# A change to a kernel

A Trainium2 kernel in raw Bass. Each change is traced through the code before it is run; then its result is given, and at the end why.

## The inputs

From the reference program:

~~~python
kernel_name = 'mk_decoder_postln_d1_seqx_r8_08af9e'
~~~

The reference program's inputs, by name, type and shape:

~~~text
x: float32 [2, 256, 512]
ctx_4096: float32 [2, 512, 512]
L0_attn_A_log: float32 [512, 16]
L0_attn_D: float32 [512]
L0_attn_x_proj_w: float32 [48, 512]
L0_attn_dt_proj_w: float32 [512, 16]
L0_attn_dt_proj_b: float32 [512]
L0_xattn_Wq: float32 [512, 4096]
L0_xattn_Wk: float32 [512, 1024]
L0_xattn_Wv: float32 [512, 1024]
L0_xattn_Wo: float32 [4096, 512]
L0_xattn_q_norm_w: float32 [128]
L0_xattn_k_norm_w: float32 [128]
L0_ffn_W_gate: float32 [512, 8]
L0_ffn_b_gate: float32 [8]
L0_ffn_W_e: float32 [8, 512, 512]
L0_ffn_b_e: float32 [8, 512]
~~~

## The kernel

This version passes the check below. Parts that the changes do not touch are left out, as marked.

~~~python
import concourse.bass as bass
from concourse import mybir
from contextlib import ExitStack
fp32 = mybir.dt.float32
fp16 = mybir.dt.float16
u32 = mybir.dt.uint32
ALU = mybir.AluOpType
ACT = mybir.ActivationFunctionType
AX = mybir.AxisListType
P = 128
NB, SX, SC, DM = 2, 256, 512, 512
NT = NB * SX
TT = NT // P
CT = NB * SC // P
HC = DM // P
NS, DTR = 16, 16
NCH = 4
NPC = NS // NCH
KVH, HD, GRP = 8, 128, 4
KX = SX
KL = SC + SX
KT = KL // P
SLOTS = GRP * TT
NE = 8
RMS_EPS, LN_EPS = 1e-6, 1e-5
PIECES = 8 + CT + 8
PC_K, PC_V = 0, 12
PC_C = (8, 16)
SLOT_LD = 4
def decoder_layer(nc, xT, pieces, wx, wdt, dtb, alog, dskip, qnw, knw, wa, wb,
                  wg, bg, be, scratch, out):
    ctx = ExitStack()
    with ctx:
        def sb(name, shape, dt=fp32):
            return ctx.enter_context(nc.sbuf_tensor(name, shape, dt))
        def sem(name):
            return ctx.enter_context(nc.semaphore(name))
        class Arena:
            def __init__(self, name, kbytes):
                self.t, self.at, self.size = sb(name, [P, kbytes * 256]), 0, kbytes * 256
            def view(self, words, dt=fp32):
                v = self.t[:, self.at:self.at + words]
                self.at += words
                assert self.at <= self.size, (self.at, self.size)
                return v if dt == fp32 else v.bitcast(dt)
            def again(self):
                self.at = 0
# ... lines 48 to 70 left out
        wg_s = sb("wg_s", [P, HC, NE])
        bg_s = sb("bg_s", [P, NE])
        iot = sb("iot", [P, NE])
        RA = Arena("RA", 48)
# ... lines 75 to 83 left out
        RB = Arena("RB", 84)
# ... lines 85 to 88 left out
        W = [RB.view(NPC * SX) for _ in range(NCH)]
# ... lines 90 to 96 left out
        HW = HC * SX
# ... lines 98 to 111 left out
        x2T = RB.view(HC * NT).rearrange("p (c t) -> p c t", c=HC)
# ... lines 113 to 115 left out
        def pb(name, banks):
            return ctx.enter_context(nc.psum_tensor(name, [P, banks * 512], fp32))
        PS = [pb("PS0", 2), pb("PS1", 2)]
        PTT, PO, PG = pb("PTT", 2), pb("PO", 1), pb("PG", 1)
# ... lines 120 to 125 left out
        q0b = [PO[:, :], PTT[:, 0:512], PTT[:, 512:1024], PG[:, :]]
        fbank = [PS[0][:, 0:512], PS[0][:, 512:1024], PS[1][:, 0:512], PS[1][:, 512:1024]]
        S = {n: sem(n) for n in (
# ... lines 129 to 142 left out
        N_SMALL = 8
        block = ctx.enter_context(nc.Block())
        def bc_chunk(b, c):
            for dst, row in ((Bb, 0), (Cb, NS)):
                src = scratch[row + c * NPC:row + (c + 1) * NPC, b * SX:(b + 1) * SX]
                nc.sync.dma_start(dst[:, c * NPC:(c + 1) * NPC, :], src.partition_broadcast(P)).then_inc(bc_ld[c], 16)
        @block.sync
        def _(sp):
            for c in range(HC):
                sp.dma_start(xT_s[:, c, :], xT[c * P:(c + 1) * P, :]).then_inc(x_ld[c], 16)
            def piece(i, k):
                sp.dma_start(stg[k], pieces[i * SLOT_LD + k, :, :]).then_inc(pc_ld[k], 16)
            for k in range(SLOT_LD):
                piece(0, k)
            def refill(i):
                for k in range(SLOT_LD):
                    sp.wait_ge(S["split_v"] if k < 2 else S["split_p"], 2 * i - 1 + k % 2)
                    piece(i, k)
            refill(1)
            sp.wait_ge(S["xp_sb"], 1)
            sp.dma_start(scratch, xp_s[DTR:DTR + 2 * NS, :]).then_inc(S["bc_out"], 16)
            refill(2)
            sp.wait_ge(S["bc_out"], 16)
            for c in range(NCH - 1):
                bc_chunk(0, c)
            refill(3)
            bc_chunk(0, NCH - 1)
            with sp.Fori(4, PIECES // SLOT_LD) as i:
                refill(i)
            for c in range(NCH):
                sp.wait_ge(S["g_ready"], HC * NCH - NCH + c + 1)
                bc_chunk(1, c)
            sp.wait_ge(S["r_ev"], NB * HC + 1)
            sp.dma_start(wA_f, wa[0]).then_inc(S["a_ld"], 16)
            sp.dma_start(wB_f, wb[0]).then_inc(S["b_ld"], 16)
            sp.wait_ge(S["kv_mm"], 4 * (CT + TT))
            sp.dma_start(be_s, be.partition_broadcast(P)).then_inc(S["ld_be"], 16)
            with sp.Fori(1, KVH + NE // 2) as i:
                sp.wait_ge(S["a_split"], i)
                sp.dma_start(wA_f, wa[i]).then_inc(S["a_ld"], 16)
                sp.wait_ge(S["b_split"], i)
                sp.dma_start(wB_f, wb[i]).then_inc(S["b_ld"], 16)
            for t in range(TT):
                sp.wait_ge(S["ln_x"], 2 * TT + t + 1)
                sp.dma_start(out[t], x1[:, t, :]).then_inc(S["o_dma"], 16)
            sp.wait_ge(S["o_dma"], 16 * TT)
        @block.gpsimd
        def _(pool):
# ... lines 191 to 198 left out
            def waited():
                pool.sem_inc(S["pool_waited"], 1)
            def hi_lo(src, hi, lo, s_hi, n, s_lo):
                pool.tensor_scalar(hi, src, 1.0, 1.0, ALU.mult, ALU.mult).then_inc(s_hi, 1)
                pool.wait_ge(s_hi, n + 1)
                pool.tensor_tensor(lo, src, hi, ALU.subtract).then_inc(s_lo, 1)
            def split(i):
                for k in (2, 3):
                    pool.wait_ge(pc_ld[k], 16 * i + 16)
                    hi_lo(stg[k], pc[0][:, i * SLOT_LD + k, :], pc[1][:, i * SLOT_LD + k, :],
                          S["split_hi_p"], 2 * i + k - 2, S["split_p"])
            def rk_of(j):
                pool.wait_ge(S["k_sq"], 2 * j + 2)
                waited()
                pool.tensor_scalar(rk[:, :], ssk[:, :], 1.0 / HD, RMS_EPS, ALU.mult, ALU.add).then_inc(S["rk_tmp"], 1)
                pool.wait_ge(S["rk_tmp"], j + 1)
                pool.tensor_tensor(rk[:, :], rk[:, :], half[:, :], ALU.pow).then_inc(S["k_r"], 1)
            def scan_step(b, i, first=False):
                j = i + HC * b
                pool.tensor_tensor(u_s, dt_s[:, j, :], xT_s[:, i, b * SX:(b + 1) * SX], ALU.mult)\
                    .then_inc(S["u_ready"], 1)
                for c in range(NCH):
                    pool.wait_ge(bc_ld[c], 32 * (b + 1))
                    if c == 0:
                        pool.wait_ge(S["u_ready"], j + 1)
                    if c % 2:
                        pool.wait_ge(S["y_mm"], 2 * j + c // 2 + 1)
                    elif not first:
                        pool.wait_ge(S["pair_added_v"] if c else S["pair_added_p"], j)
                    ub = u_s.unsqueeze(1).broadcast_to([P, NPC, SX])
                    pool.tensor_tensor(W[c].rearrange("p (n t) -> p n t", n=NPC), Bb[:, c * NPC:(c + 1) * NPC, :],
                                       ub, ALU.mult).then_inc(S["dBx_ready"], 1)
                pool.wait_ge(S["g_ready"], NCH * j + 2)
                pool.tensor_tensor(W[1], W[1], W[0], ALU.add).then_inc(S["pair_added_p"], 1)
                if first:
                    split(4)
                    split(5)
                rk_of(j)
            def w_piece(s, i, c, free=None):
                if free:
                    pool.wait_ge(*free)
                f, w, ld, h, sp_ = ((wA_f, wA, "a_ld", "a_hi", "a_split"), (wB_f, wB, "b_ld", "b_hi", "b_split"))[s]
                if c == 0:
                    pool.wait_ge(S[ld], 16 * i + 16)
                    waited()
                pool.tensor_scalar(w[0][:, c, :], f[:, c, :], 1.0, 1.0, ALU.mult, ALU.mult).then_inc(S[h], 1)
                pool.wait_ge(S[h], 4 * i + c + 1)
                last = pool.tensor_tensor(w[1][:, c, :], f[:, c, :], w[0][:, c, :], ALU.subtract)
                if c == HC - 1:
                    last.then_inc(S[sp_], 1)
            def ln_rstd(m):
                h = 2 * (m % 2)
                pool.wait_ge(S["ln_mv"], 2 * (m + 1))
                pool.tensor_scalar(rstd[:, h:h + 2], mv[:, h:h + 2, 1], LN_EPS, 1.0, ALU.add, ALU.mult)\
                    .then_inc(S["ln_eps"], 1)
                pool.wait_ge(S["ln_eps"], m + 1)
                pool.tensor_tensor(rstd[:, h:h + 2], rstd[:, h:h + 2], half[:, 0:2], ALU.pow).then_inc(S["ln_rstd"], 1)
            for i in range(4):
                split(i)
            pool.wait_ge(S["dt_ready"], 1)
            scan_step(0, 0, first=True)
# ... lines 260 to 266 left out
            rk_of(CT)
            pool.wait_ge(S["y_mm"], 2 * NB * HC + 2)
            for c in range(HC):
                w_piece(0, 0, c)
            with pool.Fori(CT + 1, CT + TT) as j:
                rk_of(j)
            def cq_of(n):
                h = n[1]
                pool.wait_ge(S["ss_read"], 4 * n[0] + h + 1)
                pool.tensor_tensor(cq[:, h, :], ssq[:, h, :], half[:, 0:TT], ALU.pow).then_inc(S["cq_done"], 1)
            for h in range(GRP - 1):
                cq_of((0, h))
            def slot(g, s, first=False, last=False):
                n = SLOTS * g + s
                if not (first and s == 0):
                    pool.wait_ge(S["rl_done"], n)
                    k = (s - 1) % SLOTS
                    waited()
                    pool.tensor_scalar(Pb[(s - 1) % 4], Pb[(s - 1) % 4], rl[:, k:k + 1], 1.0, ALU.mult, ALU.mult)\
                        .then_inc(S["norm_done"], 1)
                if last:
                    return
                if s == 0:
                    if not first:
                        pool.wait_ge(S["exp_done"], n)
                    cq_of((g, 3))
                if s in (1, 3, 5, 7):
                    w_piece(0, g + 1, s // 2, (S["q_mm"], 4 * g + 4) if s == 1 else None)
                if s in (8, 10, 12, 14):
                    w_piece(1, g, s // 2 - 4, (S["wo_mm"], 4 * g) if s == 8 and not first else None)
            def body(g, first=False, final=False):
                for s in range(SLOTS):
                    slot(g, s, first)
                    if not final and s in (10, 12, 14):
                        cq_of((g + 1, s // 2 - 5))
            body(0, first=True)
            with pool.Fori(1, KVH - 1) as g:
                body(g)
# ... lines 305 to 307 left out
            ln_rstd(3)
            pool.wait_ge(S["wo_mm"], 4 * KVH)
            for c in range(HC):
                w_piece(1, KVH, c)
# ... lines 312 to 319 left out
        def _(act):
# ... lines 321 to 357 left out
            def k_square(j, blk):
                act.wait_ge(S["kv_mm"], 4 * j + blk + 1)
                act.wait_ge(S["k_tr"], 2 * j + blk + 1)
                for h in range(4):
                    last = act.activation(kn[blk][:, h * HD:(h + 1) * HD], kvp[blk][:, h * HD:(h + 1) * HD], ACT.Square,
                                          accum_out=ssk[:, 4 * blk + h:4 * blk + h + 1])
                last.then_inc(S["k_sq"], 1)
            def k_high(j, blk, dst):
                act.wait_ge(S["k_tr"], 2 * j + blk + 3)
                act.activation(dst, ktp[blk].rearrange("p (h t) -> p h t", h=4), ACT.Copy, scale=qkw[:, 0:1])\
                    .then_inc(S["k_hi"], 1)
            def v_high(j, blk, dst):
                act.wait_ge(S["kv_mm"], 4 * j + 2 + blk + 1)
                act.activation(dst, kvp[2 + blk], ACT.Copy).then_inc(S["v_hi"], 1)
            act.wait_ge(S["qkw_ready"], 2)
            act.wait_ge(S["dt_ready"], 1)
            def y_evac(b, i):
                act.wait_ge(S["y_mm"], 2 * (i + HC * b) + 4)
                act.activation(x1[:, 2 * b:2 * b + 2, bass.ts(i, P)], yp, ACT.Copy).then_inc(S["r_ev"], 1)
            def ctx_k_high(b, i):
                j = i + HC * b
                for k in range(2):
                    k_high(j, k, kTc[0][:, 4 * k:4 * k + 4, bass.ts(j, P)])
            def scan_step(b, i, former):
                j = i + HC * b
                vd = [Vc[0][:, j, 512 * k:512 * k + 512] for k in range(2)]
                exps((j, i), 0)
                exps((j, i), 1)
                if former:
                    y_evac(*former)
                    ctx_k_high(*former)
                act.activation(xd[:, :], xT_s[:, i, b * SX:(b + 1) * SX], ACT.Copy, scale=dsk_s[:, bass.ds(i, 1)])\
                    .then_inc(S["xd_ready"], 1)
                k_square(j, 0)
                exps((j, i), 2)
                k_square(j, 1)
                exps((j, i), 3)
                v_high(j, 0, vd[0])
                v_high(j, 1, vd[1])
# ... lines 397 to 413 left out
            def kv_high(t):
                j = t + CT
                for blk in range(2):
                    k_square(j, blk)
                for blk in range(2):
                    v_high(j, blk, Vx[0][:, t, 512 * blk:512 * blk + 512])
                    k_high(j, blk, kTx[0][:, 4 * blk:4 * blk + 4, bass.ts(t, P)])
# ... lines 421 to 425 left out
            def q_evac(g, h, bank=PG, first=False):
                n = 4 * g + h
                act.wait_ge(S["q_mm"], n + 1)
                act.activation(q[0][:, h, :], bank[:, :], ACT.Copy).then_inc(S["q_hi"], 1)
                if not (first and h == 0):
                    act.wait_ge(S["ss_mm"], n)
                act.activation(sqq, bank[:, :], ACT.Square).then_inc(S["q_sq"], 1)
            def slot(g, s, first=False, final=False):
                n = SLOTS * g + s
                if not (first and s < 2):
                    act.wait_ge(S["t_done"], n - 1)
                    if not (first and s < 4):
                        act.wait_ge(S["pv_done"], n - 3)
                    act.activation(pt[s % 2][0], PTT[:, 0:KL].rearrange("p (k n) -> p k n", k=KT), ACT.Copy)\
                        .then_inc(S["pt_hi"], 1)
                act.wait_ge(S["negb_done"], n + 1)
                if not (first and s < 4):
                    act.wait_ge(S["t_done"], n - 3)
                h, t = s // 4, s % 4
                act.activation(Pb[s % 4], PS[s % 2][:, 0:KL], ACT.Exp, scale=cq[:, h, t:t + 1],
                               bias=negb[:, s:s + 1], accum_out=lsum[:, s:s + 1]).then_inc(S["exp_done"], 1)
                if s % 4 == 2 and not (first and s == 2):
                    h = (s // 4 - 1) % 4
                    act.wait_ge(S["pv_done"], n - 2)
                    if s > 2 and not first:
                        act.wait_ge(S["wo_mm"], 4 * g)
                    act.activation(oT[0][:, h, :], PO[:, :], ACT.Copy).then_inc(S["o_hi"], 1)
                if not final and s in (9, 11, 13, 15):
                    q_evac(g + 1, (s - 9) // 2)
            act.wait_ge(S["kv_mm"], 4 * (CT + TT))
            for h in range(GRP):
                q_evac(0, h, q0b[h], first=True)
# ... lines 458 to 464 left out
            for s in range(3):
# ... lines 466 to 471 left out
                else:
                    act.wait_ge(S["pv_done"], n - 2)
                    act.activation(oT[0][:, 3, :], PO[:, :], ACT.Copy).then_inc(S["o_hi"], 1)
            xT_high(2, True)
            xT_high(3, True)
            def relu(ep, u, t, first=False):
                J = 8 * ep + 4 * u + t
                act.wait_ge(S["z_done"], J + 1)
                if not (first and u == 0 and t < 2):
                    act.wait_ge(S["acc_done"], J - 1)
                act.activation(rb[t % 2], zb[t % 2], ACT.Relu, scale=wsel[:, t, bass.ds(2 * ep + u, 1)])\
                    .then_inc(S["relu_done"], 1)
# ... lines 484 to 492 left out
        def _(dve):
            def split(i, k):
                dve.wait_ge(pc_ld[k], 16 * i + 16)
                dve.tensor_copy(pc[0][:, i * SLOT_LD + k, :], stg[k]).then_inc(S["split_hi_v"], 1)
                dve.wait_ge(S["split_hi_v"], 2 * i + k + 1)
                dve.tensor_tensor(pc[1][:, i * SLOT_LD + k, :], stg[k], pc[0][:, i * SLOT_LD + k, :], ALU.subtract)\
                    .then_inc(S["split_v"], 1)
# ... lines 500 to 502 left out
            def splits(i):
                split(i, 0)
                split(i, 1)
            splits(0)
            splits(1)
            dve.wait_ge(S["A_exp"], 1)
            dve.tensor_scalar(A_s[:, :], A_s[:, :], -1.0, None, ALU.mult).then_inc(S["A_ready"], 1)
            def sp_error(b):
                dve.wait_ge(S["sp_exp"], b + 1)
                dve.tensor_scalar(sp_u[b], sp_e[b], 1.0, None, ALU.add).then_inc(S["sp_v"], 1)
                dve.wait_ge(S["sp_v"], b + 1)
                dve.scalar_tensor_tensor(sp_u[b], sp_u[b], -1.0, sp_e[b], ALU.add, ALU.subtract).then_inc(S["sp_diff"], 1)
            def sp_positive(b):
                for c in range(HC):
                    dve.tensor_scalar(dt_s[:, HC * b + c, :], dtp[b][c], dtb_s[:, c:c + 1], 0.0, ALU.add, ALU.max)\
                        .then_inc(S["sp_max"], 1)
            def sp_sum(b):
                e, l, u = sp_e[b], sp_l[b], sp_u[b]
                d = flat(dt_s[:, HC * b:HC * b + HC, :])
                dve.wait_ge(S["sp_inv"], b + 1)
                dve.tensor_tensor(u, u, e, ALU.mult).then_inc(S["sp_v"], 1)
                dve.wait_ge(S["sp_v"], NB + 2 * b + 1)
                dve.tensor_tensor(l, l, u, ALU.subtract).then_inc(S["sp_v"], 1)
                dve.wait_ge(S["sp_v"], NB + 2 * b + 2)
                dve.wait_ge(S["sp_max"], HC * (b + 1))
                dve.tensor_tensor(d, d, l, ALU.add).then_inc(S["dt_ready"], 1)
            sp_error(0)
            dve.wait_ge(S["sp_exp"], 1)
            sp_positive(0)
            sp_error(1)
            splits(2)
            sp_sum(0)
            dve.wait_ge(S["dt_ready"], 1)
            for k in range(2):
                z = dA[k].rearrange("p (n t) -> p n t", n=NPC)[:, :, 0:1]
                dve.memset(z, 0.0).then_inc(S["zero_ready"], 1)
            dve.sem_inc(S["h_ready"], 2)
            sp_positive(1)
            splits(3)
            def k_norm(j, blk):
                dve.wait_ge(S["k_r"], j + 1)
                dve.tensor_tensor(kn[blk].rearrange("p (h d) -> p h d", h=4), kvp[blk].rearrange("p (h d) -> p h d", h=4),
                                  rk[:, 4 * blk:4 * blk + 4].unsqueeze(2).broadcast_to([P, 4, HD]), ALU.mult).then_inc(S["k_n"], 1)
            def k_low(j, blk, hi, lo):
                dve.wait_ge(S["k_hi"], 2 * j + blk + 1)
                dve.scalar_tensor_tensor(lo, ktp[blk].rearrange("p (h t) -> p h t", h=4), qkw[:, 0:1], hi,
                                         ALU.mult, ALU.subtract).then_inc(S["k_lo"], 1)
            def v_low(j, blk, hi, lo):
                dve.wait_ge(S["v_hi"], 2 * j + blk + 1)
                dve.tensor_tensor(lo, kvp[2 + blk], hi, ALU.subtract).then_inc(S["v_lo"], 1)
            def ctx_k_low(b, i, blk):
                j = i + HC * b
                k_low(j, blk, *[kTc[w][:, 4 * blk:4 * blk + 4, bass.ts(j, P)] for w in range(2)])
            def scan_step(b, i, former):
                j = i + HC * b
                vd = [[Vc[w][:, j, 512 * k:512 * k + 512] for w in range(2)] for k in range(2)]
                def scan(c):
                    dve.wait_ge(S["dA_ready"], NCH * j + c + 1)
                    dve.wait_ge(S["dBx_ready"], NCH * j + c + 1)
                    dve.tensor_tensor_scan(W[c], dA[c % 2], W[c], 0.0, ALU.mult, ALU.add).then_inc(S["h_ready"], 1)
                    dve.wait_ge(S["h_ready"], NCH * j + c + 3)
                    dve.tensor_tensor(W[c], W[c], Cb[:, c * NPC:(c + 1) * NPC, :].rearrange("p n t -> p (n t)"),
                                      ALU.mult).then_inc(S["g_ready"], 1)
                scan(0)
                scan(1)
                if former:
                    ctx_k_low(*former, 0)
                else:
                    sp_sum(1)
                scan(2)
                if former:
                    ctx_k_low(*former, 1)
                else:
                    splits(4)
                scan(3)
                dve.wait_ge(S["g_ready"], NCH * j + NCH)
                dve.tensor_tensor(W[3], W[3], W[2], ALU.add).then_inc(S["pair_added_v"], 1)
                if not former:
                    splits(5)
                k_norm(j, 0)
                k_norm(j, 1)
                v_low(j, 0, *vd[0])
                v_low(j, 1, *vd[1])
            scan_step(0, 0, None)
            with dve.Fori(1, HC) as i:
                scan_step(0, i, (0, i - 1))
            def stats(m):
                for t in range(2):
                    dve.bn_stats(lnst[:, m % 2 * 2 + t, :], x1[:, m % 2 * 2 + t, :]).then_inc(S["ln_st"], 1)
                for t in range(2):
                    dve.wait_ge(S["ln_st"], 2 * m + t + 1)
                    dve.bn_aggr(mv[:, m % 2 * 2 + t, :], lnst[:, m % 2 * 2 + t, :]).then_inc(S["ln_mv"], 1)
            def apply_norm(m):
                dve.wait_ge(S["ln_mv"], 2 * m + 2)
                dve.wait_ge(S["ln_rstd"], m + 1)
                for t in range(m % 2 * 2, m % 2 * 2 + 2):
                    dve.tensor_scalar(x1[:, t, :], x1[:, t, :], mv[:, t, 0:1], rstd[:, t:t + 1],
                                      ALU.subtract, ALU.mult).then_inc(S["ln_x"], 1)
            def xT_low(m):
                for c in range(2):
                    bank = xtb[m % 2][c].rearrange("p (c t) -> p c t", c=2)
                    part = (slice(None), slice(2 * c, 2 * c + 2), slice(m % 2 * SX, (m % 2 + 1) * SX))
                    dve.wait_ge(S["xT_hi"], 2 * m + c + 1)
                    dve.tensor_tensor(xh[1][part], bank, xh[0][part], ALU.subtract).then_inc(S["xT_lo"], 1)
            def kv_low(t):
                j = t + CT
                k_norm(j, 0)
                k_norm(j, 1)
                for blk in range(2):
                    v_low(j, blk, *[Vx[w][:, t, 512 * blk:512 * blk + 512] for w in range(2)])
                    k_low(j, blk, *[kTx[w][:, 4 * blk:4 * blk + 4, bass.ts(t, P)] for w in range(2)])
# ... lines 614 to 629 left out
            def q_low(g, h, bank=PG):
                dve.wait_ge(S["q_hi"], 4 * g + h + 1)
                dve.wait_ge(S["q_sq"], 4 * g + h + 1)
                dve.tensor_tensor(q[1][:, h, :], bank[:, :], q[0][:, h, :], ALU.subtract).then_inc(S["q_lo"], 1)
            def ss_evac(g, h, bank=PG):
                dve.wait_ge(S["ss_mm"], 4 * g + h + 1)
                dve.tensor_scalar(ssq[:, h, :], bank[:, 0:TT], HD * RMS_EPS, None, ALU.add).then_inc(S["ss_read"], 1)
            def pt_low(n, s):
                dve.wait_ge(S["pt_hi"], n - 1)
                dve.tensor_tensor(pt[s % 2][1], PTT[:, 0:KL].rearrange("p (k n) -> p k n", k=KT), pt[s % 2][0],
                                  ALU.subtract).then_inc(S["pt_lo"], 1)
            def o_low(n, h):
                dve.wait_ge(S["o_hi"], n)
                dve.tensor_tensor(oT[1][:, h, :], PO[:, :], oT[0][:, h, :], ALU.subtract).then_inc(S["o_lo"], 1)
            def wo_add(g, t, bank=PG):
                dve.wait_ge(S["wo_mm"], 4 * g + t + 1)
                dve.tensor_tensor(x1[:, t, :], x1[:, t, :], bank[:, :], ALU.add).then_inc(S["wo_add"], 1)
            def recip(n, s):
                dve.wait_ge(S["exp_done"], n)
                k = (s - 1) % SLOTS
                dve.reciprocal(rl[:, k:k + 1], lsum[:, k:k + 1]).then_inc(S["rl_done"], 1)
            def slot(g, s, first=False, final=False):
                n = SLOTS * g + s
                if not (first and s == 0):
                    recip(n, s)
                dve.wait_ge(S["s_mm"], n + 1)
                dve.reduce_max(mx[:, s:s + 1], PS[s % 2][:, 0:KL], AX.X).then_inc(S["mx_done"], 1)
                if s % 4 == 0:
                    dve.wait_ge(S["cq_done"], 4 * g + s // 4 + 1)
                dve.wait_ge(S["mx_done"], n + 1)
                dve.scalar_tensor_tensor(negb[:, s:s + 1], mx[:, s:s + 1], -1.0, cq[:, s // 4, s % 4:s % 4 + 1],
                                         ALU.mult, ALU.mult).then_inc(S["negb_done"], 1)
                if not (first and s < 2):
                    pt_low(n, s)
                if s % 4 == 2 and not (first and s == 2):
                    o_low(4 * g + s // 4, (s // 4 - 1) % 4)
                if s == 0:
                    ss_evac(g, 3)
                if s in (3, 4, 5, 6) and not first:
                    wo_add(g - 1, s - 3)
                if not final:
                    if s in (9, 11, 13, 15):
                        q_low(g + 1, (s - 9) // 2)
                    if s in (10, 12, 14):
                        ss_evac(g + 1, (s - 10) // 2)
            dve.wait_ge(S["kv_mm"], 4 * (CT + TT))
            for h in range(GRP):
                q_low(0, h, q0b[h])
# ... lines 678 to 690 left out
            for b in range(NB):
                for t in range(2 * b, 2 * b + 2):
                    wo_add(KVH - 1, t, fbank[t])
                dve.wait_ge(S["wo_add"], 4 * (KVH - 1) + 2 * b + 2)
                stats(2 + b)
            apply_norm(2)
            apply_norm(3)
            xT_low(2)
            xT_low(3)
            dve.wait_ge(S["const_ready"], 4 + NE)
            for t in range(TT):
                dve.wait_ge(S["lg_mm"], TT)
                dve.tensor_tensor(lgt[:, t, :], PO[:, t * NE:(t + 1) * NE], bg_s[:, :], ALU.add)\
                    .then_inc(S["lg_b"], 1)
# ... lines 705 to 721 left out
            def bias(ep, u, t, first=False):
                J = 8 * ep + 4 * u + t
                dve.wait_ge(S["f_mm"], J + 1)
                if not (first and u == 0 and t < 2):
                    dve.wait_ge(S["relu_done"], J - 1)
                dve.tensor_tensor(zb[t % 2], fbank[t], be_s[:, 2 * ep + u, :], ALU.add).then_inc(S["z_done"], 1)
            def gather(J, t):
                dve.wait_ge(S["relu_done"], J + 1)
                dve.tensor_tensor(x1[:, t, :], x1[:, t, :], rb[t % 2], ALU.add).then_inc(S["acc_done"], 1)
            for u in range(2):
                for t in range(TT):
                    bias(0, u, t, first=True)
                    if u or t:
                        if 4 * u + t > 4:
                            dve.wait_ge(S["acc_done"], 4 * u + t - 4)
                        gather(4 * u + t - 1, (t - 1) % 4)
            with dve.Fori(1, NE // 2) as ep:
                for u in range(2):
                    for t in range(TT):
                        bias(ep, u, t)
                        J = 8 * ep + 4 * u + t
                        dve.wait_ge(S["acc_done"], J - 4)
                        gather(J - 1, (t - 1) % 4)
            gather(4 * NE - 1, 3)
            dve.wait_ge(S["acc_done"], 4 * NE)
            for b in range(NB):
                stats(4 + b)
            for b in range(NB):
                apply_norm(4 + b)
        @block.tensor
        def _(pe):
            pe.wait_ge(S["ld_wx"], 16)
# ... lines 754 to 759 left out
            for b in range(NB):
                for c in range(HC):
                    pe.matmul(dtp[b][c], wdt_s[0:DTR, c * P:(c + 1) * P], xp_s[0:DTR, b * SX:(b + 1) * SX],
                              start=True, stop=True).then_inc(S["dtl_mm"], 1)
            pe.wait_ge(S["const_ready"], 2)
            PASS = ((0, 0), (0, 1), (1, 0))
            def kv_block(j, blk, src, w0):
                if blk < 2:
                    pe.wait_ge(S["k_n"], 2 * j + blk + 1)
                else:
                    pe.wait_ge(S["v_lo"], 2 * j + blk - 1)
                m = 0
                for a, w in PASS:
                    for c in range(HC):
                        last = pe.matmul(kvp[blk], src(a, c), pc[w][:, w0 + c, :], start=(m == 0), stop=(m == 11))
                        m += 1
                last.then_inc(S["kv_mm"], 1)
            def k_transpose(j, blk):
                pe.wait_ge(S["k_n"], 2 * j + blk + 3)
                pe.wait_ge(S["k_lo"], 2 * j + blk + 1)
                for h in range(4):
                    last = pe.transpose(ktp[blk][:, h * P:(h + 1) * P], kn[blk][:, h * P:(h + 1) * P], ident[:, :])
                last.then_inc(S["k_tr"], 1)
            def y_sum(b, i, pair):
                j = i + HC * b
                if pair == 0:
                    pe.wait_ge(S["xd_ready"], j + 1)
                    pe.wait_ge(S["r_ev"], j + 1)
                    for t in range(2):
                        pe.matmul(yp[:, t, :], xd[:, t * P:(t + 1) * P], ident[:, :], start=True, stop=False)
                pe.wait_ge(S["pair_added_v"] if pair else S["pair_added_p"], j + 1)
                for t in range(2):
                    for n in range(NPC):
                        at = n * SX + t * P
                        last = pe.matmul(yp[:, t, :], W[2 * pair + 1][:, at:at + P], ident[:, :], start=False,
                                         stop=(pair == 1 and n == NPC - 1))
                last.then_inc(S["y_mm"], 1)
# ... lines 797 to 802 left out
            for b in range(NB):
                with pe.Fori(0, HC) as i:
                    j = i + HC * b
                    def src(a, c):
                        return pc[a][:, PC_C[b] + j, c * P:(c + 1) * P]
                    def splits(groups):
                        pe.wait_ge(S["split_v"], 2 * groups)
                        pe.wait_ge(S["split_p"], 2 * groups)
                    splits((3, 6)[b])
                    kv_block(j, 0, src, PC_K)
                    kv_block(j, 1, src, PC_K + 4)
                    splits((5, 6)[b])
                    kv_block(j, 2, src, PC_V)
                    kv_block(j, 3, src, PC_V + 4)
                    y_sum(b, i, 0)
                    y_sum(b, i, 1)
                    k_transpose(j, 0)
                    k_transpose(j, 1)
            def xT_transpose(m):
                pe.wait_ge(S["ln_x"], 2 * m + 2)
                for c in range(HC):
                    for t in range(2):
                        last = pe.transpose(xtb[m % 2][c // 2][:, c % 2 * SX + t * P:c % 2 * SX + (t + 1) * P],
                                            x1[:, m % 2 * 2 + t, c * P:(c + 1) * P], ident[:, :])
                    if c % 2:
                        last.then_inc(S["xT_tr"], 1)
            def kv_tile(t):
                def src(a, c):
                    return xh[a][:, c, bass.ts(t, P)]
                j = t + CT
                kv_block(j, 0, src, PC_K)
                kv_block(j, 1, src, PC_K + 4)
                kv_block(j, 2, src, PC_V)
                kv_block(j, 3, src, PC_V + 4)
                k_transpose(j, 0)
                k_transpose(j, 1)
            pe.wait_ge(S["v_lo"], 2 * CT + 2)
            xT_transpose(0)
            pe.wait_ge(S["xT_lo"], 2)
            kv_tile(0)
            pe.wait_ge(S["r_ev"], NB * HC + 1)
            xT_transpose(1)
            pe.wait_ge(S["xT_lo"], 4)
            with pe.Fori(1, TT) as t:
                kv_tile(t)
            def q_job(g, h, bank=PG):
                if h == 0:
                    pe.wait_ge(S["a_split"], g + 1)
                m = 0
                for w, a in PASS:
                    for c in range(HC):
                        last = pe.matmul(bank[:, :], wA[w][:, c, h * HD:(h + 1) * HD], xh[a][:, c, :],
                                         start=(m == 0), stop=(m == 11))
                        m += 1
                last.then_inc(S["q_mm"], 1)
            def ss_job(g, h, bank=PG):
                pe.wait_ge(S["q_sq"], 4 * g + h + 1)
                pe.wait_ge(S["q_lo"], 4 * g + h + 1)
                for t in range(TT):
                    last = pe.matmul(bank[:, t:t + 1], sqq[:, t * P:(t + 1) * P], ones[:, :], start=True, stop=True)
                last.then_inc(S["ss_mm"], 1)
            def wo_job(g, t, bank=PG):
                if t == 0:
                    pe.wait_ge(S["b_split"], g + 1)
                    pe.wait_ge(S["o_lo"], 4 * g + 4)
                m = 0
                for a, w in PASS:
                    for h in range(GRP):
                        last = pe.matmul(bank[:, :], oT[a][:, h, t * P:(t + 1) * P], wB[w][:, h, :],
                                         start=(m == 0), stop=(m == 11))
                        m += 1
                last.then_inc(S["wo_mm"], 1)
            def scores(g, s, n, first):
                h, t = s // 4, s % 4
                b = t // 2
                if not (first and s < 2):
                    pe.wait_ge(S["exp_done"], n - 1)
                if t == 0:
                    pe.wait_ge(S["q_lo"], 4 * g + h + 1)
                for m, (a, w) in enumerate(PASS):
                    pe.matmul(PS[s % 2][:, 0:SC], q[a][:, h, t * P:(t + 1) * P], kTc[w][:, g, b * SC:(b + 1) * SC],
                              start=(m == 0), stop=(m == 2))
                for m, (a, w) in enumerate(PASS):
                    last = pe.matmul(PS[s % 2][:, SC:KL], q[a][:, h, t * P:(t + 1) * P],
                                     kTx[w][:, g, b * KX:(b + 1) * KX], start=(m == 0), stop=(m == 2))
                last.then_inc(S["s_mm"], 1)
            def probs_T(s, n, first):
                pe.wait_ge(S["norm_done"], n - 1)
                if not (first and s < 3):
                    pe.wait_ge(S["pt_lo"], n - 2)
                for k in range(KT):
                    last = pe.transpose(PTT[:, k * P:(k + 1) * P], Pb[(s - 2) % 4][:, k * P:(k + 1) * P], ident[:, :])
                last.then_inc(S["t_done"], 1)
            def values(g, s, n, first):
                k4 = (s - 3) % SLOTS
                t = k4 % 4
                b = t // 2
                pe.wait_ge(S["pt_lo"], n - 2)
                if t == 0 and not (first and s == 3):
                    pe.wait_ge(S["o_lo"], 4 * g + k4 // 4)
                m = 0
                for w, a in PASS:
                    for k in range(KT):
                        v = Vc[w][:, b * 4 + k, bass.ts(g, HD)] if k < 4 else Vx[w][:, b * 2 + k - 4, bass.ts(g, HD)]
                        last = pe.matmul(PO[:, t * P:(t + 1) * P], v, pt[(s - 3) % 2][a][:, k, :],
                                         start=(m == 0), stop=(m == 3 * KT - 1))
                        m += 1
                last.then_inc(S["pv_done"], 1)
            def slot(g, s, first=False, final=False):
                n = SLOTS * g + s
                scores(g, s, n, first)
                if not (first and s < 2):
                    probs_T(s, n, first)
                if not (first and s < 3):
                    values(g if s >= 3 else g - 1, s, n, first)
                if s == 0:
                    ss_job(g, 3)
                if s in (3, 4, 5, 6) and not first:
                    if s == 3:
                        pe.wait_ge(S["ss_read"], 4 * g + 4)
                    else:
                        pe.wait_ge(S["wo_add"], 4 * g - 4 + s - 3)
                    wo_job(g - 1, s - 3)
                if not final:
                    if s in (9, 11, 13, 15):
                        h = (s - 9) // 2
                        if h == 0:
                            if first:
                                pe.wait_ge(S["ss_read"], 4)
                            else:
                                pe.wait_ge(S["wo_add"], 4 * g)
                        else:
                            pe.wait_ge(S["ss_read"], 4 * g + 4 + h)
                        q_job(g + 1, h)
                    if s in (10, 12, 14):
                        ss_job(g + 1, (s - 10) // 2)
            pe.wait_ge(S["k_lo"], 2 * (CT + TT) + 2)
            pe.wait_ge(S["v_lo"], 2 * (CT + TT) + 2)
            for h in range(GRP):
# ... lines 942 to 953 left out
                if s < 2:
                    probs_T(s, n, False)
                values(KVH - 1, s, n, False)
            for t in range(TT):
                wo_job(KVH - 1, t, fbank[t])
            xT_transpose(2)
            xT_transpose(3)
            pe.wait_ge(S["xT_f"], 4)
            pe.wait_ge(S["xT_lo"], 6)
            for t in range(TT):
                for c in range(HC):
                    last = pe.matmul(PO[:, t * NE:(t + 1) * NE], x2T[:, c, t * P:(t + 1) * P], wg_s[:, c, :],
                                     start=(c == 0), stop=(c == HC - 1))
                last.then_inc(S["lg_mm"], 1)
            pe.wait_ge(S["xT_lo"], 8)
            def expert(ep, u, first=False):
                pe.wait_ge(S[("a_split", "b_split")[u]], KVH + 1 + ep)
                w = (wA, wB)[u]
                for t in range(TT):
                    if not (first and u == 0):
                        pe.wait_ge(S["z_done"], 8 * ep + 4 * u + t - 3)
                    m = 0
                    for a, l in PASS:
                        for c in range(HC):
                            last = pe.matmul(fbank[t], xh[a][:, c, t * P:(t + 1) * P], w[l][:, c, :],
                                             start=(m == 0), stop=(m == 11))
                            m += 1
                    last.then_inc(S["f_mm"], 1)
# ... lines 982 to 986 left out
def flat(a):
    return a.rearrange("p c t -> p (c t)")
def kernel(x, ctx_4096, L0_attn_A_log, L0_attn_D, L0_attn_x_proj_w, L0_attn_dt_proj_w, L0_attn_dt_proj_b,
# ... lines 990 to 994 left out
    def a(v):
        return np.asarray(v)
    def chunked(w, cols):
        w = a(w)
        return w.reshape(HC, P, -1, cols).transpose(2, 1, 0, 3)
# ... lines 1000 to 1025 left out
    args = {k: nc.dram_tensor(k, v.shape, mybir.dt.from_np(v.dtype), kind="ExternalInput").ap() for k, v in arrays.items()}
    args["scratch"] = nc.dram_tensor("scratch", (2 * NS, NT), fp32).ap()
    args["out"] = nc.dram_tensor("out", (TT, P, DM), fp32, kind="ExternalOutput").ap()
# ... lines 1029 to 1032 left out
~~~

## The check

Each version is built for the chip and then run in the instruction-level simulator with its race detector on. The run must end, and the outputs must be finite and agree with the reference within bounds. A version can fail by a data race, a semaphore race, a deadlock, NaN or inf, wrong values, a read of memory that it has not written, or a refusal by the build. The simulator fills memory that was never written with NaN and refuses most reads of bytes that still belong to an earlier tile.

## Change 1, to the kernel above

~~~diff
--- before.py
+++ after.py
@@ -21,6 +21,10 @@
 KL = SC + SX
 KT = KL // P
 SLOTS = GRP * TT
+WO_AT = (3, 4, 5, 6)
+Q_AT = (11, 13, 15, 1)
+SS_AT = (12, 14, 0, 2)
+A_AT, B_AT = (3, 4, 6, 8), (10, 11, 13, 15)
 NE = 8
 RMS_EPS, LN_EPS = 1e-6, 1e-5
 PIECES = 8 + CT + 8
@@ -163,10 +167,11 @@
             sp.dma_start(scratch, xp_s[DTR:DTR + 2 * NS, :]).then_inc(S["bc_out"], 16)
             refill(2)
             sp.wait_ge(S["bc_out"], 16)
-            for c in range(NCH - 1):
-                bc_chunk(0, c)
+            bc_chunk(0, 0)
+            bc_chunk(0, 1)
             refill(3)
-            bc_chunk(0, NCH - 1)
+            bc_chunk(0, 2)
+            bc_chunk(0, 3)
             with sp.Fori(4, PIECES // SLOT_LD) as i:
                 refill(i)
             for c in range(NCH):
@@ -228,12 +233,13 @@
                     ub = u_s.unsqueeze(1).broadcast_to([P, NPC, SX])
                     pool.tensor_tensor(W[c].rearrange("p (n t) -> p n t", n=NPC), Bb[:, c * NPC:(c + 1) * NPC, :],
                                        ub, ALU.mult).then_inc(S["dBx_ready"], 1)
+                    if first and c in (1, 2):
+                        split(2 + c)
                 pool.wait_ge(S["g_ready"], NCH * j + 2)
                 pool.tensor_tensor(W[1], W[1], W[0], ALU.add).then_inc(S["pair_added_p"], 1)
+                rk_of(j)
                 if first:
-                    split(4)
                     split(5)
-                rk_of(j)
             def w_piece(s, i, c, free=None):
                 if free:
                     pool.wait_ge(*free)
@@ -253,7 +259,7 @@
                     .then_inc(S["ln_eps"], 1)
                 pool.wait_ge(S["ln_eps"], m + 1)
                 pool.tensor_tensor(rstd[:, h:h + 2], rstd[:, h:h + 2], half[:, 0:2], ALU.pow).then_inc(S["ln_rstd"], 1)
-            for i in range(4):
+            for i in range(3):
                 split(i)
             pool.wait_ge(S["dt_ready"], 1)
             scan_step(0, 0, first=True)
@@ -286,19 +292,17 @@
                         .then_inc(S["norm_done"], 1)
                 if last:
                     return
-                if s == 0:
-                    if not first:
-                        pool.wait_ge(S["exp_done"], n)
-                    cq_of((g, 3))
-                if s in (1, 3, 5, 7):
-                    w_piece(0, g + 1, s // 2, (S["q_mm"], 4 * g + 4) if s == 1 else None)
-                if s in (8, 10, 12, 14):
-                    w_piece(1, g, s // 2 - 4, (S["wo_mm"], 4 * g) if s == 8 and not first else None)
+                if s in SS_AT[2:] and not (first and s == SS_AT[2]):
+                    cq_of((g, SS_AT.index(s)))
+                if s in A_AT:
+                    w_piece(0, g + 1, A_AT.index(s), (S["q_mm"], 4 * g + 4) if s == A_AT[0] else None)
+                if s in B_AT:
+                    w_piece(1, g, B_AT.index(s), (S["wo_mm"], 4 * g) if s == B_AT[0] and not first else None)
             def body(g, first=False, final=False):
                 for s in range(SLOTS):
                     slot(g, s, first)
-                    if not final and s in (10, 12, 14):
-                        cq_of((g + 1, s // 2 - 5))
+                    if not final and s in SS_AT[:2]:
+                        cq_of((g + 1, SS_AT.index(s)))
             body(0, first=True)
             with pool.Fori(1, KVH - 1) as g:
                 body(g)
@@ -450,8 +454,10 @@
                     if s > 2 and not first:
                         act.wait_ge(S["wo_mm"], 4 * g)
                     act.activation(oT[0][:, h, :], PO[:, :], ACT.Copy).then_inc(S["o_hi"], 1)
-                if not final and s in (9, 11, 13, 15):
-                    q_evac(g + 1, (s - 9) // 2)
+                if s == Q_AT[3] and not first:
+                    q_evac(g, 3)
+                if s in Q_AT[:3] and not final:
+                    q_evac(g + 1, Q_AT.index(s))
             act.wait_ge(S["kv_mm"], 4 * (CT + TT))
             for h in range(GRP):
                 q_evac(0, h, q0b[h], first=True)
@@ -528,16 +534,15 @@
                 dve.tensor_tensor(d, d, l, ALU.add).then_inc(S["dt_ready"], 1)
             sp_error(0)
             dve.wait_ge(S["sp_exp"], 1)
+            splits(2)
             sp_positive(0)
             sp_error(1)
-            splits(2)
             sp_sum(0)
             dve.wait_ge(S["dt_ready"], 1)
             for k in range(2):
                 z = dA[k].rearrange("p (n t) -> p n t", n=NPC)[:, :, 0:1]
                 dve.memset(z, 0.0).then_inc(S["zero_ready"], 1)
             dve.sem_inc(S["h_ready"], 2)
-            sp_positive(1)
             splits(3)
             def k_norm(j, blk):
                 dve.wait_ge(S["k_r"], j + 1)
@@ -564,6 +569,8 @@
                     dve.tensor_tensor(W[c], W[c], Cb[:, c * NPC:(c + 1) * NPC, :].rearrange("p n t -> p (n t)"),
                                       ALU.mult).then_inc(S["g_ready"], 1)
                 scan(0)
+                if not former:
+                    sp_positive(1)
                 scan(1)
                 if former:
                     ctx_k_low(*former, 0)
@@ -663,15 +670,17 @@
                     pt_low(n, s)
                 if s % 4 == 2 and not (first and s == 2):
                     o_low(4 * g + s // 4, (s // 4 - 1) % 4)
-                if s == 0:
-                    ss_evac(g, 3)
-                if s in (3, 4, 5, 6) and not first:
-                    wo_add(g - 1, s - 3)
+                if s in SS_AT[2:] and not (first and s == SS_AT[2]):
+                    ss_evac(g, SS_AT.index(s), q0b[3] if first else PG)
+                if s in WO_AT and not first:
+                    wo_add(g - 1, WO_AT.index(s))
+                if s == Q_AT[3] and not first:
+                    q_low(g, 3)
                 if not final:
-                    if s in (9, 11, 13, 15):
-                        q_low(g + 1, (s - 9) // 2)
-                    if s in (10, 12, 14):
-                        ss_evac(g + 1, (s - 10) // 2)
+                    if s in Q_AT[:3]:
+                        q_low(g + 1, Q_AT.index(s))
+                    if s in SS_AT[:2]:
+                        ss_evac(g + 1, SS_AT.index(s))
             dve.wait_ge(S["kv_mm"], 4 * (CT + TT))
             for h in range(GRP):
                 q_low(0, h, q0b[h])
@@ -691,9 +700,12 @@
             for b in range(NB):
                 for t in range(2 * b, 2 * b + 2):
                     wo_add(KVH - 1, t, fbank[t])
-                dve.wait_ge(S["wo_add"], 4 * (KVH - 1) + 2 * b + 2)
-                stats(2 + b)
+                if b == 0:
+                    dve.wait_ge(S["wo_add"], 4 * KVH - 2)
+                    stats(2)
             apply_norm(2)
+            dve.wait_ge(S["wo_add"], 4 * KVH)
+            stats(3)
             apply_norm(3)
             xT_low(2)
             xT_low(3)
@@ -735,19 +747,24 @@
                         if 4 * u + t > 4:
                             dve.wait_ge(S["acc_done"], 4 * u + t - 4)
                         gather(4 * u + t - 1, (t - 1) % 4)
-            with dve.Fori(1, NE // 2) as ep:
+            def experts(ep, final=False):
                 for u in range(2):
                     for t in range(TT):
                         bias(ep, u, t)
                         J = 8 * ep + 4 * u + t
                         dve.wait_ge(S["acc_done"], J - 4)
                         gather(J - 1, (t - 1) % 4)
+                        if final and u == 1 and t == 2:
+                            dve.wait_ge(S["acc_done"], J)
+                            stats(4)
+            with dve.Fori(1, NE // 2 - 1) as ep:
+                experts(ep)
+            experts(NE // 2 - 1, final=True)
             gather(4 * NE - 1, 3)
+            apply_norm(4)
             dve.wait_ge(S["acc_done"], 4 * NE)
-            for b in range(NB):
-                stats(4 + b)
-            for b in range(NB):
-                apply_norm(4 + b)
+            stats(5)
+            apply_norm(5)
         @block.tensor
         def _(pe):
             pe.wait_ge(S["ld_wx"], 16)
@@ -811,8 +828,10 @@
                     splits((3, 6)[b])
                     kv_block(j, 0, src, PC_K)
                     kv_block(j, 1, src, PC_K + 4)
+                    splits((4, 6)[b])
+                    kv_block(j, 2, src, PC_V)
                     splits((5, 6)[b])
-                    kv_block(j, 2, src, PC_V)
+                    pe.wait_ge(S["sp_max"], 2 * HC)
                     kv_block(j, 3, src, PC_V + 4)
                     y_sum(b, i, 0)
                     y_sum(b, i, 1)
@@ -861,17 +880,19 @@
                 for t in range(TT):
                     last = pe.matmul(bank[:, t:t + 1], sqq[:, t * P:(t + 1) * P], ones[:, :], start=True, stop=True)
                 last.then_inc(S["ss_mm"], 1)
-            def wo_job(g, t, bank=PG):
-                if t == 0:
-                    pe.wait_ge(S["b_split"], g + 1)
-                    pe.wait_ge(S["o_lo"], 4 * g + 4)
-                m = 0
-                for a, w in PASS:
-                    for h in range(GRP):
+            def wo_job(g, t, bank=PG, heads=range(GRP)):
+                for h in heads:
+                    if t == 0 and h == 0:
+                        pe.wait_ge(S["b_split"], g + 1)
+                        pe.wait_ge(S["o_lo"], 4 * g + 3)
+                    if t == 0 and h == GRP - 1:
+                        pe.wait_ge(S["o_lo"], 4 * g + 4)
+                    for a, w in PASS:
                         last = pe.matmul(bank[:, :], oT[a][:, h, t * P:(t + 1) * P], wB[w][:, h, :],
-                                         start=(m == 0), stop=(m == 11))
-                        m += 1
-                last.then_inc(S["wo_mm"], 1)
+                                         start=(h == 0 and (a, w) == PASS[0]),
+                                         stop=(h == GRP - 1 and (a, w) == PASS[-1]))
+                if GRP - 1 in heads:
+                    last.then_inc(S["wo_mm"], 1)
             def scores(g, s, n, first):
                 h, t = s // 4, s % 4
                 b = t // 2
@@ -913,29 +934,34 @@
                 scores(g, s, n, first)
                 if not (first and s < 2):
                     probs_T(s, n, first)
-                if not (first and s < 3):
+                if s % 4 != 3 and not (first and s < 3):
                     values(g if s >= 3 else g - 1, s, n, first)
-                if s == 0:
-                    ss_job(g, 3)
-                if s in (3, 4, 5, 6) and not first:
-                    if s == 3:
+                if s in SS_AT[2:] and not (first and s == SS_AT[2]):
+                    ss_job(g, SS_AT.index(s))
+                if s in WO_AT and not first:
+                    t = WO_AT.index(s)
+                    if t == 0:
                         pe.wait_ge(S["ss_read"], 4 * g + 4)
                     else:
-                        pe.wait_ge(S["wo_add"], 4 * g - 4 + s - 3)
-                    wo_job(g - 1, s - 3)
+                        pe.wait_ge(S["wo_add"], 4 * g - 4 + t)
+                    wo_job(g - 1, t)
+                if s == Q_AT[3] and not first:
+                    pe.wait_ge(S["ss_read"], 4 * g + 3)
+                    q_job(g, 3)
                 if not final:
-                    if s in (9, 11, 13, 15):
-                        h = (s - 9) // 2
-                        if h == 0:
-                            if first:
-                                pe.wait_ge(S["ss_read"], 4)
-                            else:
-                                pe.wait_ge(S["wo_add"], 4 * g)
+                    if s in Q_AT[:3]:
+                        h = Q_AT.index(s)
+                        if h:
+                            pe.wait_ge(S["ss_read"], 4 * g + 4 + h)
+                        elif first:
+                            pe.wait_ge(S["ss_read"], 4)
                         else:
-                            pe.wait_ge(S["ss_read"], 4 * g + 4 + h)
+                            pe.wait_ge(S["wo_add"], 4 * g)
                         q_job(g + 1, h)
-                    if s in (10, 12, 14):
-                        ss_job(g + 1, (s - 10) // 2)
+                    if s in SS_AT[:2]:
+                        ss_job(g + 1, SS_AT.index(s))
+                if s % 4 == 3:
+                    values(g, s, n, first)
             pe.wait_ge(S["k_lo"], 2 * (CT + TT) + 2)
             pe.wait_ge(S["v_lo"], 2 * (CT + TT) + 2)
             for h in range(GRP):
@@ -954,23 +980,33 @@
                 if s < 2:
                     probs_T(s, n, False)
                 values(KVH - 1, s, n, False)
+                if s < 2:
+                    pe.wait_ge(S["exp_done"], n - 1)
+                    for t in (2 * s, 2 * s + 1):
+                        wo_job(KVH - 1, t, fbank[t], range(GRP - 1))
             for t in range(TT):
-                wo_job(KVH - 1, t, fbank[t])
+                wo_job(KVH - 1, t, fbank[t], (GRP - 1,))
             xT_transpose(2)
-            xT_transpose(3)
-            pe.wait_ge(S["xT_f"], 4)
-            pe.wait_ge(S["xT_lo"], 6)
-            for t in range(TT):
-                for c in range(HC):
-                    last = pe.matmul(PO[:, t * NE:(t + 1) * NE], x2T[:, c, t * P:(t + 1) * P], wg_s[:, c, :],
-                                     start=(c == 0), stop=(c == HC - 1))
-                last.then_inc(S["lg_mm"], 1)
-            pe.wait_ge(S["xT_lo"], 8)
+            def logits():
+                pe.wait_ge(S["xT_f"], 4)
+                pe.wait_ge(S["xT_lo"], 6)
+                for t in range(TT):
+                    for c in range(HC):
+                        last = pe.matmul(PO[:, t * NE:(t + 1) * NE], x2T[:, c, t * P:(t + 1) * P], wg_s[:, c, :],
+                                         start=(c == 0), stop=(c == HC - 1))
+                    last.then_inc(S["lg_mm"], 1)
             def expert(ep, u, first=False):
                 pe.wait_ge(S[("a_split", "b_split")[u]], KVH + 1 + ep)
                 w = (wA, wB)[u]
                 for t in range(TT):
-                    if not (first and u == 0):
+                    if first and u == 0:
+                        pe.wait_ge(S["wo_add"], 4 * KVH)
+                        pe.wait_ge(S["xT_lo"], 6 + t // 2 * 2)
+                        if t == 1:
+                            xT_transpose(3)
+                        if t == 2:
+                            logits()
+                    else:
                         pe.wait_ge(S["z_done"], 8 * ep + 4 * u + t - 3)
                     m = 0
                     for a, l in PASS:
~~~

### Trace

**1. Hunks, in order.**
- New tables: `WO_AT` 3-6, `Q_AT` 11,13,15,1, `SS_AT` 12,14,0,2, `A_AT` 3,4,6,8, `B_AT` 10,11,13,15.
- SP: `refill(3)` precedes `bc_chunk(0, 2)`.
- Pool: `split(3)` and `split(4)` follow W chunks 1 and 2; `rk_of` precedes `split(5)`. The `exp_done` wait before `cq_of` is gone; `w_piece` and `cq_of` slots move.
- ACT: `q_evac(g,3)` moves to slot 1 of g.
- DVE: `splits(2)` precedes `sp_positive(0)`, and `sp_positive(1)` follows `scan(0)`. `q_low`/`ss_evac` slots change; `stats(2)`, `stats(3)`, `stats(4)`, `stats(5)` are interleaved with `apply_norm`.
- PE: `splits((4, 6)[b])` and a `sp_max` wait; `wo_job` is head-major and splittable; `values` is last in slots 3 mod 4; `xT_transpose(3)` and `logits` sit inside the first expert.

**2. Start-up cycle?** `refill(3)` waits split_v and split_p for 5, 6. DVE `splits(2)` and Pool `split(2)` give 6 each, both before `dt_ready`. `refill(2)` needs 3, 4 and `xp_sb`. Pool c=1 needs `y_mm` 1; the counts elsewhere (`2*NB*HC + 2`) show an offset of 2. `split(3)` then needs pc_ld 64, from `refill(3)`. `split(4)` needs 80 from `refill(4)`, which wants 7, 8: Pool `split(3)` and DVE `splits(3)` supply them. `refill(5)` wants 9, 10: Pool `split(4)` and DVE `splits(4)` after `scan(2)`. DVE `scan(3)` needs Pool c=3, behind `split(4)` only. `rk_of(0)` needs k_sq 2, from kv_mm 1 and 2, which need groups 0-2. No cycle.

**3. Are the pieces split when PE reads them?** Block 2 reads pieces 12-15, which is group 3; `splits(4)` waits 8. Block 3 reads 16-19, group 4; `splits(5)` waits 10. The b=0 context is 8-11, group 2, under `splits(3)`. Correct.

**4. Does `sp_max` hang PE?** It wants 8; `sp_positive(1)` runs after `scan(0)`, which needs ACT's first exps and Pool's first chunk. Neither depends on block 3. ACT reaches `v_high(0,1)` only after exps 3, so scans are not held. `sp_sum(1)` waits `sp_max` 8 itself.

**5. PSUM overlap of dtp with kvp?** Formerly split_v 6 implied `sp_positive(0)` had been issued and split_v 10 implied `sp_positive(1)`. Now blocks 0 and 1 may begin before `sp_positive(0)`, and block 2 before `sp_positive(1)`. Safe only if dtp[0] lies outside kvp[0..1] and dtp[1] outside kvp[2]. Old code already let blocks 0, 1 precede `sp_positive(1)`, so dtp[1] is not there. The new wait before block 3 covers kvp[3] and everything later. The views dtp, kvp, ktp and yp are on left-out lines. Eight banks leave five outside kvp[0..2], enough for the four dtp needs, but the lines cannot be checked. This stays open.

**6. PG over one group (g≥1).** Slot 0 `ss_job(g,2)`, 1 `q_job(g,3)` after ss_read 4g+3, 2 `ss_job(g,3)`, 3 `wo_job` after ss_read 4g+4, 4-6 after wo_add, 11 `q_job(g+1,0)` after wo_add 4g, 13 and 15 after ss_read 4g+5 and 4g+6. Every `ss_job` waits both q_sq and q_lo. For g=0, slots 0 and 1 are skipped and slot 2 does head 3; q_job(1,0) waits ss_read 4. DVE reads `q0b[3]`, which is `PG[:, :]`, the bank PE writes. For g=7, slots 0-2 still run, slots 11-15 do not. Counts stay monotone: ss_read 4g+3 at slot 0, 4g+4 at slot 2.

**7. q, sqq, cq overwrites.** `q_evac(g,3)` overwrites q[3], last read by scores in slots 12-15 of g-1. It waits q_mm 4g+4, later in PE order; the Trainium skill's TensorE page states that matmuls complete in program order. sqq waits ss_mm 4g+3, slot 0's job. For cq[3] at slot 2: was the removed `exp_done` wait needed? Pool has already waited rl_done 16g+2, and that reciprocal waited exp_done 16g+2, so exp 16g-1 is finished. cq[2] at slot 0 has rl_done 16g. The old wait was implied. Users: slot 8 wants cq_done 4g+3 (Pool slot 0), slot 12 wants 4g+4 (Pool slot 2). ssq[3] is overwritten after DVE waited cq_done 4g in the previous slot 12.

**8. Weights.** `w_piece(0,g+1)` at slot 3 waits q_mm 4g+4, from PE slot 1, so wA of g is no longer read. Its a_ld 16(g+2) requires SP past b_split g, finished in slot 15 of g-1. It finishes at slot 8, before the q job in slot 11. wB at slot 10 waits wo_mm 4g (slot 6); b_split g+1 comes at slot 15, before the next slot 3.

**9. Late `values`.** At s=3, wo_job waits o_lo 4g, from DVE slot 2. ACT slot 4 waits pv_done n-3, exactly slot 3's increment. At slot 11 q_job waits a_split from Pool slot 8, which needs only rl_done 16g+8. No cycle.

**10. Split wo_job.** At s=0, n=128: exp_done 127 frees PS0 (slot 126); at n=129, 128 frees PS1. The maxima were read before those exps through negb_done. Heads 0-2 need o_lo 31, which slot 14 of g=7 supplies; head 3 needs 32. Start only at h=0 first pass, one group per bank; nothing else starts there between. wo_mm increments only with head 3, four times, reaching 32. The last loop's `n` is left out, but its use in `values` fits this count.

**11. LayerNorm.** wo_add 30 covers t=0,1 before `stats(2)`; 32 before `stats(3)`. `apply_norm(2)` needs ln_rstd 3 from ln_mv 6 only. At the end, J=30: `gather(29)` makes acc_done 30, and rows 0, 1 had their last gathers at 28, 29. `stats(4)` is therefore complete input. `apply_norm(4)` needs ln_mv 10. Output waits 9-12 still match rows 0-3.

**12. First expert.** t=0,1 read tokens 0-255 (xT_lo 6) while the m=3 evacuation writes tokens 256-511: disjoint. t=2 waits xT_lo 8, then logits wait xT_f 4. z_done is not needed until expert u=1, which follows lg_mm. Does `xT_transpose(3)` overwrite fbank[0] holding t=0's product? xtb[1] is left out. The printed `r_ev` wait before `xT_transpose(1)` suggests yp's bank is there, but its address is not shown. fbank[2], fbank[3] would be covered by the xT_lo 8 wait; fbank[0] or [1] would not.

**13. Weighing.** All printed counts close and no cycle appears. The riskiest printed access is the cq overwrite, closed by `pool.wait_ge(S["rl_done"], n)`. What remains are two unseen PSUM alias maps (dtp against kvp, xtb[1] against fbank); if one fails, a race or wrong values would come first. The placement of `sp_max` exactly between blocks 2 and 3 fits a map on which it is sufficient. The forecast is a pass.

Verdict before the run: it passes the check (chance of passing: 75 in 100).

### Result

The version passed the check.

## Why change 1 passed

A near version deadlocked:

~~~text
DeadlockException: Deadlock detected!
simulate(): machine quiescent with 43 timeline(s) still parked — deadlock:
  core 0 I-167: parked on SemWait { wait: SyncWait { sync_type: semaphore, id: 158, ant_name: Some("b_split"), wait_mode: sem_ge_reg, wait_value: None, wait_reg: Some("SP_SP___fori_155_i_snap_158") }, receive_overhead_ns: 0 }
  core 0 I-1713: parked on SemWait { wait: SyncWait { sync_type: semaphore, id: 171, ant_name: Some("wo_mm"), wait_mode: sem_ge_reg, wait_value: None, wait_reg: Some("Activation_tmp_1659") }, receive_overhead_ns: 8 }
[cut]
~~~

From that version to this one:

~~~diff
--- before.py
+++ after.py
@@ -22,5 +22,5 @@
 KT = KL // P
 SLOTS = GRP * TT
-WO_AT = (3, 5, 7, 9)
+WO_AT = (3, 4, 5, 6)
 Q_AT = (11, 13, 15, 1)
 SS_AT = (12, 14, 0, 2)
~~~

The tightest place is when the last output projection of the previous group is issued. ACT slot 6 of group g first issues its exp, then runs `act.wait_ge(S["wo_mm"], 4 * g)`, a line the change leaves alone. `WO_AT = (3, 4, 5, 6)` puts the fourth `wo_job(g - 1, t)` in PE slot 6. That job needs only wo_add 4g-1, from DVE slot 5, and its earlier waits in that slot need nothing after ACT's wait.

With `(3, 5, 7, 9)` the fourth job moves to slot 9. By the code's counts, PE slot 8 has `probs_T` wait pt_lo 16g+6. DVE supplies that in slot 7, after pt_hi 16g+6 from ACT slot 7. ACT is still in slot 6, waiting for wo_mm 4g, which PE has raised only to 4g-1. In the first looped group that is 3 against 4.

The message shows ACT parked on `wo_mm`. SP parked on `b_split` follows likely, since Pool's first wB piece sits in slot 10. The printed part names no PE wait, so the PE end is likely. The rule comes from the code: a wait in slot s cannot depend on work that PE issues only after needing ACT's next slot.

The trace in hindsight. The forecast was right. No single step decided it: steps 6 to 10 closed most semaphore counts, but none tested ACT's slot 6 wait on wo_mm 4g, the one that the near version breaks. Step 9's "No cycle" holds for this version without that test. Step 2, "behind `split(4)` only", is false: Pool c=3 also follows `split(3)` and waits bc_ld[3] 32 and y_mm 2. Step 9, "needs only rl_done 16g+8", is false: the last wA piece also stands behind q_mm 4g+4 and a_ld 16(g+2) from slot 3. Steps 5 and 12 rested on left-out PSUM views, and step 10 on a left-out `n`. The simulator pass settles those doubts for the checker only; the chip was not run.

To carry over. When jobs in a software-pipelined slot table move, find every fixed-slot wait on their semaphore in the other engines, and check that the last job is issued before its engine needs anything that follows that wait.
